# A change to a kernel

A Trainium2 kernel in raw Bass. Each change is traced through the code before it is run; then its result is given, and at the end why.

## The inputs

From the reference program:

~~~python
kernel_name = 'mk_xattn_ffn_d4_seqx_r8_e29c04'
~~~

The reference program's inputs, by name, type and shape:

~~~text
x: float32 [4, 512, 128]
ctx_1024: float32 [4, 77, 128]
mask_1x1xSxS2_fk1: float32 [1, 1, 512, 77]
mask_BxS2_bk1: bool [4, 77]
L0_xattn_Wq: float32 [128, 128]
L0_xattn_bq: float32 [128]
L0_xattn_Wk: float32 [128, 128]
L0_xattn_bk: float32 [128]
L0_xattn_Wv: float32 [128, 128]
L0_xattn_bv: float32 [128]
L0_xattn_Wo: float32 [128, 128]
L0_xattn_bo: float32 [128]
L0_ffn_gate_w: float32 [8, 128]
L0_ffn_w_up: float32 [8, 256, 128]
L0_ffn_w_down: float32 [8, 128, 256]
L0_ffn_expert_bias: float32 [8]
L1_xattn_Wq: float32 [128, 1024]
L1_xattn_Wkv: float32 [128, 2048]
L1_xattn_Wout: float32 [1024, 128]
L1_xattn_bout: float32 [128]
L1_ffn_gate_w: float32 [8, 128]
L1_ffn_gate_b: float32 [8]
L1_ffn_w1: float32 [8, 512, 128]
L1_ffn_b1: float32 [8, 512]
L1_ffn_w2: float32 [8, 128, 512]
L1_ffn_b2: float32 [8, 128]
L2_xattn_Wq: float32 [128, 1024]
L2_xattn_Wkv: float32 [128, 2048]
L2_xattn_Wo: float32 [1024, 128]
L2_xattn_bo: float32 [128]
L2_ffn_w1_w: float32 [512, 128]
L2_ffn_w1_s: float32 [512]
L2_ffn_w2_w: float32 [512, 128]
L2_ffn_w2_s: float32 [512]
L2_ffn_h1_w: float32 [512, 512]
L2_ffn_h1_s: float32 [512]
L2_ffn_h2_w: float32 [512, 512]
L2_ffn_h2_s: float32 [512]
L2_ffn_w3_w: float32 [128, 512]
L2_ffn_w3_s: float32 [128]
L3_xattn_Wq: float32 [128, 512]
L3_xattn_Wk: float32 [128, 512]
L3_xattn_Wv: float32 [128, 512]
L3_xattn_Wo: float32 [512, 128]
L3_xattn_bo: float32 [128]
L3_ffn_centroids: float32 [8, 128]
L3_ffn_w1: float32 [8, 128, 512]
L3_ffn_b1: float32 [8, 512]
L3_ffn_w2: float32 [8, 512, 128]
L3_ffn_b2: float32 [8, 128]
L3_ffn_gamma: float32 [8, 128]
L3_ffn_beta: float32 [8, 128]
~~~

## The kernel

This version passes the check below. Parts that the changes do not touch are left out, as marked.

~~~python
from contextlib import ExitStack
import numpy as np
import concourse.bass as bass
from concourse import mybir
F32 = mybir.dt.float32
F32R = mybir.dt.float32r
I32 = mybir.dt.int32
U32 = mybir.dt.uint32
U8 = mybir.dt.uint8
ALU = mybir.AluOpType
ACT = mybir.ActivationFunctionType
AX = mybir.AxisListType.X
P = 128
NT = 16
KEYS = 77
NB = 4
BK = NB * KEYS
NE = 8
EROWS = 2048 + P
SPARE = NE * EROWS
EPS = 1e-5
class Engine:
    def __init__(self, name, e, sem):
        self.name, self.e, self.sem, self.n, self.seen = name, e, sem, 0, {}
    def wait(self, *tokens):
        for t in tokens:
            if t is not None and self.seen.get(id(t[0]), 0) < t[1]:
                self.seen[id(t[0])] = t[1]
                self.e.wait_ge(*t)
    def do(self, fn, *tokens):
        self.wait(*tokens)
        self.n += 1
        fn(self.e).then_inc(self.sem, 1)
        return self.sem, self.n
    def quiet(self, fn, *tokens):
        self.wait(*tokens)
        fn(self.e)
class Dmas:
    def __init__(self, sems):
        self.sems, self.n = sems, 0
    def start(self, eng, fn, *tokens):
        k, r = self.n % len(self.sems), self.n // len(self.sems)
        self.n += 1
        sem = self.sems[k]
        if r:
            eng.wait((sem, 16 * r))
        eng.wait(*tokens)
        fn(eng.e).then_inc(sem, 16)
        return sem, 16 * (r + 1)
def program(nc, D, O):
    with ExitStack() as ctx:
        body(nc, ctx, D, O)
def body(nc, ctx, D, O):
    def sb(name, shape, dt=F32):
        return ctx.enter_context(nc.sbuf_tensor("s_" + name, shape, dt))
    def sem(name):
        return ctx.enter_context(nc.semaphore(name))
    pe, dve, act, pool, sp = (
        Engine(n, e, sem("done_" + n)) for n, e in (("pe", nc.tensor), ("dve", nc.vector), ("act", nc.scalar),
                                                    ("pool", nc.gpsimd), ("sp", nc.sync)))
    loads = {}
    load_sems = Dmas([sem(f"ld{i}") for i in range(72)])
# ... lines 63 to 68 left out
    bank = [ctx.enter_context(nc.psum_tensor(f"bank{i}", [P, 512], F32))[:, :] for i in range(8)]
    free = [None] * 8
    turn = {}
    def take(name, banks):
        k = turn.get(name, -1) + 1
        turn[name] = k
        return banks[k % len(banks)]
    top = [-(-nc.sbuf_base // 64) * 64]
    def put(name, shape, dt=F32, at=None):
        n = int(np.prod(shape[1:])) * (1 if dt == U8 else 4)
        o = top[0] if at is None else at
        if at is None:
            top[0] += -(-n // 32) * 32
        t = nc.alloc_sbuf_tensor_at("s_" + name, shape, dt, offset=o)
        return t[tuple(slice(None) for _ in shape)]
    x = put("x", [P, NT, P])
    xn = put("xn", [P, NT, P])
    ident = put("ident", [P, P])
    tri = put("tri", [P, P])
    ones = put("ones", [P, P])
    hmask = put("hmask", [P, 16])
    iota8 = put("iota8", [P, 8])
    iotar = put("iotar", [P, 16])
    iotaj = put("iotaj", [P, 39])
    ebase = put("ebase", [P, 8])
    ctxT = put("ctxT", [P, BK])
    b1T = put("b1T", [P, 32])
    b2bc = put("b2bc", [P, NE * P])
    gT = put("gT", [P, 3, 8])
    gb = put("gb", [P, 2, 8])
    bo = put("bo", [P, 4, P])
    bcol = put("bcol", [P, 3])
    s3bc = put("s3bc", [P, P])
    scol = put("scol", [P, 4, 4])
    gamT = put("gamT", [P, 8])
    betT = put("betT", [P, 8])
    mk0 = put("mk0", [P, 4, KEYS])
    mku = put("mku", [P, BK], U8)
    mk2 = put("mk2", [P, NB, KEYS])
    zero = put("zero", [P, P])
    stat = [put(f"stat{i}", [P, 16]) for i in range(9)]
    bsts = [put(f"bst{k}", [P, 4, 6]) for k in range(2)]
    bags = [put(f"bag{k}", [P, 4, 2]) for k in range(2)]
    nvs = [[put(f"nv{k}{i}", [P, 4]) for i in range(6)] for k in range(2)]
    ra = [put(f"ra{i}", [P, 4, 8]) for i in range(8)]
    m8 = put("m8", [P, 4, 8])
    i8 = put("i8", [P, 4, 8], U32)
    ixf = put("ixf", [P, 2, 4])
    OH = put("OH", [P, 2, NT, 8])
    POS = put("POS", [P, NT, 8])
    Sg = put("Sg", [P, 8])
    Eb = put("Eb", [P, 4, 8])
    slf = put("slf", [P, 2, 4])
    sli = put("sli", [P, 2, NT], I32)
    yli = put("yli", [P, 2, NT], I32)
    wgt = put("wgt", [P, 2, NT])
    ysf = put("ysf", [P, 2, NT])
    ytmp = put("ytmp", [P, NT, 8])
    cnt = put("cnt", [P, 8])
    cmp16 = put("cmp16", [P, 8, 16])
    cs = [put(f"cs{i}", [P, 16]) for i in range(4)]
    jt = [put(f"jt{i}", [P, 39, 8]) for i in range(3)]
    jf = [put(f"jf{i}", [P, 39]) for i in range(2)]
    je = put("je", [P, 40], I32)
    jr = put("jr", [P, 40], I32)
    tl = put("tl", [P, 8], I32)
    tlf = put("tlf", [P, 8])
    xb = [put(f"xb{i}", [P, P]) for i in range(2)]
    yg = [put(f"yg{i}", [P, P]) for i in range(8)]
    at_x = top[0]
    xq = put("xq", [P, 4, P])
    xT = [put(f"xT{i}", [P, 4, P]) for i in range(3)]
    moe1 = put("moe1", [P, 4096])
    moe2 = put("moe2", [P, 4096])
    arena = put("arena", [P, 5632])
    wk = put("wk", [P, 1024])
    wv = put("wv", [P, 1024])
    wqT = put("wqT", [P, 8, P])
    wo = put("wo", [P, 8, P])
    at_k = top[0]
    GM = put("GM", [P, 4, 512])
    VW = put("VW", [P, NB, 10, P])
    A = put("A", [P, NB, 16 * KEYS])
    at_s = top[0]
    S = [put(f"S{i}", [P, 16 * KEYS]) for i in range(3)]
    PT = [put(f"PT{i}", [P, 10, P]) for i in range(2)]
    xe = [put(f"xe{i}", [P, P]) for i in range(4)]
    xeT = [put(f"xeT{i}", [P, P]) for i in range(2)]
    yo = [put(f"yo{i}", [P, P]) for i in range(4)]
    Vbd = put("Vbd", [P, 16 * KEYS], at=at_s)
    VWT = put("VWT", [P, NB, 16 * KEYS], at=at_s)
    hs = [put(f"hs{i}", [P, 512], at=at_x + 2048 * i) for i in range(2)]
    hT = [put(f"hT{i}", [P, 512], at=at_x + 4096 + 2048 * i) for i in range(2)]
    at_a = at_s - 4 * NB * 16 * KEYS
    fa, fb = ([put(f"f{n}{i}", [P, 4, 512], at=at_a + 16384 * m + 8192 * i) for i in range(2)]
              for m, n in enumerate("ab"))
    ft = [put(f"ft{i}", [P, 512], at=at_a + 32768 + 2048 * i) for i in range(2)]
    xf = [put(f"xf{i}", [P, 4, P], at=at_k + 2048 * i) for i in range(4)]
    scratch = {}
    for L, nbk in (("L0", 39), ("L1", 23), ("L3", 23)):
        scratch[L] = (nc.dram_tensor(f"xs_{L}", [SPARE + P, P], F32, kind="Internal").ap(),
                      nc.dram_tensor(f"ys_{L}", [nbk * P, P], F32, kind="Internal").ap())
    def load(key, dst, src, *tokens, eng=None):
        loads[key] = load_sems.start(eng or sp, lambda e: e.dma_start(dst, src), *tokens)
    def v_loads(L, inner):
        load(L + "wv", wv[:, 0:inner], D[L + "_wv"], kw_free[0])
        load(L + "wo", wo[:, 0:inner // P, :], D[L + "_wo"], kw_free[0])
    def k_loads(L, inner, *wq_free):
        load(L + "wk", wk[:, 0:inner], D[L + "_wk"], kw_free[1])
        load(L + "wqT", wqT[:, 0:inner // P, :], D[L + "_wqT"], kw_free[1], *wq_free)
    load("ctxT", ctxT[:, :], D["ctxT"])
    load("L0wk", wk[:, 0:P], D["L0_wk"])
    load("bcol", bcol[:, :], D["bcol"])
    load("hmask", hmask[:, :], D["hmask"], eng=act)
    for g in range(4):
        load(f"x{g}", x[:, 4 * g:4 * g + 4, :], D["x"][:, 4 * g:4 * g + 4, :], eng=act if g % 2 else sp)
    load("ident", ident[:, :], D["ident"], eng=act)
    load("L0wv", wv[:, 0:P], D["L0_wv"])
    load("L0wqT", wqT[:, 0:1, :], D["L0_wq"])
    load("L0wo", wo[:, 0:1, :], D["L0_wo"])
    load("mk0", mk0[:, :, :], D["mk0"])
    load("mku", mku[:, :], D["mku"])
    for n, t in (("bo", bo), ("gT", gT), ("gb", gb), ("tri", tri), ("iota8", iota8), ("iotar", iotar),
                 ("iotaj", iotaj), ("ebase", ebase), ("s3bc", s3bc), ("scol", scol), ("gamT", gamT),
                 ("betT", betT)):
        load(n, t[tuple(slice(None) for _ in t.shape)], D[n])
    load("L0w1", arena[:, 0:2048], D["L0_w1"])
    load("L0w2", arena[:, 2048:4096], D["L0_w2"])
    load("L1w1", moe1[:, :], D["L1_w1"])
    load("L1w2", moe2[:, :], D["L1_w2"])
    load("L1b1T", b1T[:, :], D["L1_b1T"])
    load("L1b2", b2bc[:, :], D["L1_b2"])
    t_zero = pool.do(lambda e: e.memset(zero, 0.0))
    t_ones = pool.do(lambda e: e.memset(ones, 1.0))
    for c in cs:
        t_cs = pool.do(lambda e: e.memset(c, 0.0))
    spare_done = {}
    for L in ("L0", "L1", "L3"):
        spare_done[L] = misc_d.start(sp, lambda e: e.dma_start(scratch[L][0][SPARE:SPARE + P, :], zero), t_zero)
    t_sg0 = pool.do(lambda e: e.memset(Sg, 0.0))
    def mm(out, lhsT, rhs, start, stop):
        return lambda e: e.matmul(out, lhsT, rhs, start=start, stop=stop)
    def rep(ap, n, at):
        v = ap.unsqueeze(at)
        shape = list(v.shape)
        shape[at] = n
        return v.broadcast_to(shape)
    def flat(ap):
        return ap.rearrange("p a b -> p (a b)")
    def now(eng):
        return eng.sem, eng.n
    woven = []
    def tick(n=1, hurry=False):
        for _ in range(n):
            kinds = set()
            for entry in list(woven):
                if entry[2] in kinds:
                    continue
                kinds.add(entry[2])
                entry[1] -= 1
                if entry[1] <= 0 or hurry:
                    try:
                        entry[1] = next(entry[0]) or 1
                    except StopIteration:
                        woven.remove(entry)
    def drain(*gens):
        while woven and (not gens or any(e[0] in gens for e in woven)):
            tick(1, True)
    def weave(gen, kind="before"):
        woven.append([gen, 0, kind])
        return gen
    def run(gen, ticks=1):
        for _ in gen:
            tick(ticks)
    x_ready = [loads[f"x{g}"] for g in range(4) for _ in range(4)]
    xn_free = [[] for _ in range(4)]
    ln_last = [None, None]
    def layer_norm(src, dst, g, ready, out, k):
# ... lines 247 to 258 left out
        yield 6
        w = dve.do(lambda e: e.tensor_tensor(nv[3], nv[2], nv[2], ALU.mult), w)
        yield
        w = dve.do(lambda e: e.tensor_tensor(nv[4], nv[3], nv[0], ALU.mult), w)
        yield
        w = dve.do(lambda e: e.tensor_scalar(nv[3], nv[4], -0.5, 1.5, ALU.mult, ALU.add), w)
        yield
        w = dve.do(lambda e: e.tensor_tensor(nv[5], nv[2], nv[3], ALU.mult), w)
        yield
        for t in range(4):
            w2 = dve.do(lambda e: e.tensor_scalar(dst(4 * g + t), src(4 * g + t), bag[:, t, 0:1],
                                                  nv[5][:, t:t + 1], ALU.subtract, ALU.mult), w, *xn_free[g])
            if t % 2:
                yield
        xn_free[g] = []
        ln_last[k] = w2
        out["ln"] = w2
        yield 10
    xT_free = [None, None, None]
    xq_free = [None]
    def transposed(src, g, ready, dst, dst_free, out):
        b = take("T", (4, 5))
        for t in range(4):
            w = pe.do(lambda e: e.transpose(bank[b][:, P * t:P * t + P], src(4 * g + t), ident),
                      ready, loads["ident"], free[b])
        xn_free[g].append(w)
        w = act.do(lambda e: e.activation(flat(dst), bank[b], ACT.Copy), w, *dst_free)
        free[b] = w
        out["T"] = w
        yield 8
    a_free = [()]
    kw_free = [None, None]
    gm_free = [None]
    KB = (0, 1, 2, 3)
    s_free = [None] * 3
    pt_free = [None] * 2
    def vw_out(b, n, ts, done, cols, on_dve=False):
        def copy(dst, src):
            if on_dve:
                return dve.do(lambda e: e.tensor_copy(dst, src), done, *a_free[0])
            return act.do(lambda e: e.activation(dst, src, ACT.Copy), done, *a_free[0])
        full = [t for t in ts if P * t + P <= cols]
        if full:
            w = copy(flat(VW[:, n, full[0]:full[-1] + 1, :]),
                     bank[b][:, P * (full[0] % 4):P * (full[-1] % 4) + P])
        for t in ts:
            if t not in full:
                m = cols - P * t
                w = copy(VW[0:m, n, t, :], bank[b][0:m, P * (t % 4):P * (t % 4) + P])
        free[b] = w
        return w
    def kside0(out):
        b = take("K", KB)
        w = pe.do(mm(bank[b][:, 0:BK], wk[:, 0:P], ctxT, True, True), loads["L0wk"], loads["ctxT"])
        w = dve.do(lambda e: e.tensor_scalar(GM[:, 0, 0:BK], bank[b][:, 0:BK], bcol[:, 1:2], float(8 ** -0.5),
                                             ALU.add, ALU.mult), w, loads["bcol"])
        free[b] = w
        yield
        hm = rep(hmask, KEYS, 2)
        for n in range(NB):
            wa = dve.do(lambda e: e.tensor_tensor(
                A[:, n, :].rearrange("p (h k) -> p h k", k=KEYS),
                rep(GM[:, 0, KEYS * n:KEYS * n + KEYS], 16, 1), hm, ALU.mult), w, loads["hmask"])
            out["A", n] = [wa]
            yield
        b = take("K", KB)
        w = pe.do(mm(bank[b][:, 0:BK], wv[:, 0:P], ctxT, True, True), loads["L0wv"], free[b])
        w = act.do(lambda e: e.activation(GM[:, 1, 0:BK], bank[b][:, 0:BK], ACT.Identity, bias=bcol[:, 2:3]), w)
        free[b] = w
        yield
        used = None
        for n in range(NB):
            w2 = pool.do(lambda e: e.tensor_tensor(
                Vbd.rearrange("p (h k) -> p h k", k=KEYS),
                rep(GM[:, 1, KEYS * n:KEYS * n + KEYS], 16, 1), hm, ALU.mult), w, used, loads["hmask"])
            yield
            for q in range(3):
                b = take("K", KB)
                ts = list(range(4 * q, min(4 * q + 4, 10)))
                for t in ts:
                    m = min(P, 16 * KEYS - P * t)
                    used = pe.do(mm(bank[b][0:m, P * (t % 4):P * (t % 4) + P], Vbd[:, P * t:P * t + m],
                                    wo[:, 0, :], True, True), w2, free[b], loads["L0wo"])
                out["V", n] = [vw_out(b, n, ts, used, 16 * KEYS)]
                yield
        gm_free[0] = kw_free[0] = kw_free[1] = used
        s_free[0] = used
    def kside(L, nh, out, v, gone=()):
        scale = float(64 ** -0.5)
        cols = nh * KEYS
        nt = -(-cols // P)
        slot_free = [gm_free[0]] * 4
        ws = {0: [None, None], 1: [None, None]}
        def products(q):
            left, right, ln, rn = ((wv, wo, "wv", "wo"), (wk, wqT, "wk", "wqT"))[v]
            bs = [take("K", KB), take("K", KB)]
            for p in range(4 * q, 4 * q + 4):
                for r in range(2):
                    w = pe.do(mm(bank[bs[r]][:, P * (p % 4):P * (p % 4) + P],
                                 left[64 * r:64 * r + 64, P * p:P * p + P], right[64 * r:64 * r + 64, p, :],
                                 True, True), loads[L + ln], loads[L + rn], free[bs[r]])
            k = 2 * (q % 2)
            wd = dve.do(lambda e: e.tensor_copy(GM[:, k, :], bank[bs[0]]), w, slot_free[k])
            free[bs[0]] = wd
            w = act.do(lambda e: e.activation(GM[:, k + 1, :], bank[bs[1]], ACT.Copy), w, slot_free[k + 1])
            free[bs[1]] = w
            return wd, w
        def fold(h, done):
            slot = 2 * (h // 8 % 2) + h % 2
            m = P * (h // 2 % 4)
            b = take("K", KB)
            w = pe.do(mm(bank[b][:, 0:BK], GM[:, slot, m:m + P], ctxT, True, True), free[b], done[h % 2])
            slot_free[slot] = w
            d = (VWT, A)[v][:, :, h * KEYS:(h + 1) * KEYS]
            sc = (1.0, scale)[v]
            ready = (gone, a_free[0])[v]
            src = bank[b][:, 0:BK].rearrange("p (n k) -> p n k", k=KEYS)
            if h % 2:
                w = act.do(lambda e: e.activation(d, src, ACT.Copy, scale=sc), w, *ready)
            else:
                w = dve.do(lambda e: e.tensor_scalar(d, src, sc, None, ALU.mult), w, *ready)
            ws[v][h % 2] = w
            free[b] = w
        done = {}
        for q in range(nh // 8 + 1):
            if q < nh // 8:
                done[q] = products(q)
                yield
            if q:
                for h in range(8 * q - 8, 8 * q):
                    fold(h, done[q - 1])
                    yield
        gm_free[0] = kw_free[v] = now(pe)
        if v:
            for n in range(NB):
                out["A", n] = ws[1]
            return
        k = 0
        for n in range(NB):
            for q in range(-(-nt // 4)):
                b = take("K", KB)
                ts = list(range(4 * q, min(4 * q + 4, nt)))
                for t in ts:
                    m = min(P, cols - P * t)
                    w = pe.do(lambda e: e.transpose(bank[b][0:m, P * (t % 4):P * (t % 4) + P],
                                                    VWT[:, n, P * t:P * t + m], ident), *ws[0], free[b])
                out["V", n] = vw_out(b, n, ts, w, cols, k % 2)
                k += 1
                yield
            out["V", n] = now(act), now(dve)
        for i in range(3):
            s_free[i] = w
        for i in range(2):
            pt_free[i] = w
# ... lines 413 to 416 left out
    GROUPS = {"L0": [(0, 6), (6, 12), (12, 16)], "L1": [(0, 6), (6, 10), (10, 16)],
              "L2": [(0, 6), (6, 12), (12, 16)], "L3": [(0, 6), (6, 8)]}
    BY_ROW = {"L0": 6, "L1": 10, "L2": 16, "L3": 6}
    def att_scores(L, nh, T, k, xt_ready, out):
        i = T.i
        s, C, r0 = T.s, nh * KEYS, BY_ROW[L]
        sm, nm = stat[3 + s], stat[s]
        lhs = xT[k][:, i % 4, :]
        T.e = []
        for (h0, h1) in GROUPS[L]:
            b = take("S", (0, 1, 2, 3))
            c0, c1, n = h0 * KEYS, h1 * KEYS, h1 - h0
            w = pe.do(mm(bank[b][:, 0:c1 - c0], lhs, A[:, T.n, c0:c1], True, True), xt_ready, free[b],
                      *out["A", T.n])
            src = bank[b][:, 0:c1 - c0].rearrange("p (h k) -> p h k", k=KEYS)
            dst = S[s][:, c0:c1].rearrange("p (h k) -> p h k", k=KEYS)
            if L == "L2":
                w = dve.do(lambda e: e.scalar_tensor_tensor(dst, src, -5.0, rep(mk2[:, T.n, :], n, 1),
                                                            ALU.max, ALU.min), w, t_mk2, s_free[s])
                free[b] = w
                T.e.append(act.do(lambda e: e.activation(S[s][:, c0:c1], S[s][:, c0:c1], ACT.Exp), w))
                tick()
                yield
                continue
            if L == "L0":
                w = dve.do(lambda e: e.tensor_tensor(dst, src, rep(mk0[:, i % 4, :], n, 1), ALU.add),
                           w, t_mk0, s_free[s])
                free[b] = w
                src = dst
                tick()
            wm = dve.do(lambda e: e.tensor_reduce(nm[:, h0:h1], src, AX, ALU.max, negate=True), w, st_free[s])
            tick()
            if h0 < r0:
                w = dve.do(lambda e: e.tensor_tensor(dst, src, rep(nm[:, h0:h1], KEYS, 2), ALU.add), wm, s_free[s])
                T.e.append(act.do(lambda e: e.activation(S[s][:, c0:c1], S[s][:, c0:c1], ACT.Exp), w))
                tick()
            else:
                for h in range(h0, h1):
                    a = slice(h * KEYS, h * KEYS + KEYS)
                    w = act.do(lambda e: e.activation(S[s][:, a], src[:, h - h0, :], ACT.Exp,
                                                      bias=nm[:, h:h + 1], accum_out=sm[:, h:h + 1]),
                               wm, s_free[s], st_free[s])
                    if h % 2:
                        tick()
                T.e.append(w)
            if L != "L0":
                free[b] = w
            yield
        xT_free[k] = now(pe)
    def att_norm(L, nh, T):
        s, C, r0 = T.s, nh * KEYS, BY_ROW[L]
        v = S[s][:, 0:C].rearrange("p (h k) -> p h k", k=KEYS)
        w = dve.do(lambda e: e.tensor_reduce(stat[3 + s][:, 0:r0], v[:, 0:r0, :], AX, ALU.add), *T.e, st_free[s])
        tick()
        w = dve.do(lambda e: e.reciprocal(stat[6 + s][:, 0:nh], stat[3 + s][:, 0:nh]), w)
        w = pool.do(lambda e: e.tensor_tensor(v, v, rep(stat[6 + s][:, 0:nh], KEYS, 2), ALU.mult), w)
        st_free[s] = w
        T.p = w
        tick()
    def att_transpose(L, nh, T):
        i, s, C = T.i, T.s, nh * KEYS
        nt = -(-C // P)
        k = i % 2
        T.xb = pool.do(lambda e: e.tensor_tensor(xb[k], x[:, i, :], bo[:, int(L[1]), :], ALU.add), x_ready[i],
                       loads["bo"], xb_free[k])
        T.pt = []
        for q in range(-(-nt // 4)):
            b = take("T", (4, 5))
            ts = list(range(4 * q, min(4 * q + 4, nt)))
            for t in ts:
                m = min(P, C - P * t)
                w = pe.do(lambda e: e.transpose(bank[b][0:m, P * (t % 4):P * (t % 4) + P],
                                                S[s][:, P * t:P * t + m], ident), T.p, free[b])
            full = [t for t in ts if P * t + P <= C]
            if full:
                dst = flat(PT[k][:, full[0]:full[-1] + 1, :])
                src = bank[b][:, P * (full[0] % 4):P * (full[-1] % 4) + P]
                wc = act.do(lambda e: e.activation(dst, src, ACT.Copy), w, pt_free[k])
            for t in ts:
                if t not in full:
                    m = C - P * t
                    wc = act.do(lambda e: e.activation(PT[k][0:m, t, :],
# ... lines 499 to 501 left out
            free[b] = wc
            s_free[s] = w
            tick()
            yield
    def att_out(L, nh, T, out):
        i, C = T.i, nh * KEYS
        nt = -(-C // P)
        k = i % 2
        b = 6
        for t in range(nt):
            m = min(P, C - P * t)
            w = pe.do(mm(bank[b][:, 0:P], PT[k][0:m, t, :], VW[0:m, T.n, t, :], t == 0, t == nt - 1),
                      free[b], T.pt[t // 4], *out["V", T.n])
            if t % 4 == 3:
                tick()
        pt_free[k] = w
        T.pv = w
    def att_add(T):
        i, k, b = T.i, T.i % 2, 6
        w = dve.do(lambda e: e.tensor_tensor(x[:, i, :], bank[b][:, 0:P], xb[k], ALU.add), T.pv, T.xb)
        free[b] = w
        xb_free[k] = w
        x_ready[i] = w
        tick()
    route = {"last": None, "eb": None, "sg": t_sg0, "sent": [], "oh": None, "w": None}
    def routing(L, layer, topk, g, out):
        R = route
# ... lines 529 to 587 left out
        free[b] = wpos
# ... lines 589 to 614 left out
    def schedule(L, topk, nbk, out):
        R = route
# ... lines 617 to 619 left out
        free[b] = w
# ... lines 621 to 642 left out
        w2 = dve.do(lambda e: e.tensor_tensor(c, rep(ij, 8, 2), rep(cum, nbk, 1), ALU.is_lt), w)
# ... lines 644 to 667 left out
        for k in range(topk):
            w7 = dve.do(lambda e: e.tensor_tensor(ytmp, POS, OH[:, k, :, :], ALU.mult), w7)
            yield
            w7 = dve.do(lambda e: e.tensor_reduce(ysf[:, k, :], ytmp, AX, ALU.add), w7)
# ... lines 672 to 678 left out
    def experts(L, nbk, w1, w2, hid, out, needed):
        R = route
        nh = hid // P
        xs, ys = scratch[L]
        ET = mybir.EngineType
        eng_type = {"pe": ET.PE, "dve": ET.DVE, "act": ET.Activation}
        rows, T, EV = {}, {}, {}
        stored = out["stored"] = []
        gone = [now(e) for e in (pe, dve, act, pool)]
        sp.wait(out["row"], *R["sent"], *out["tails"], spare_done[L], *gone)
        for e in (dve, act):
            e.wait(*gone)
        R["sent"] = []
        def load_block(j):
            k = blk["n"] % 4
            blk["n"] += 1
            v = nc.values_load(jr[0:1, j:j + 1], engines=[ET.SP], min_val=0, max_val=SPARE,
                               skip_runtime_bounds_check_because="by construction")
            rows[j] = k, blk_in.start(sp, lambda e: e.dma_start(xe[k], xs[bass.ds(v, P), :]), bfree["xe"][k])
        def expert_of(eng, j):
            eng.wait(out["expert"])
            EV[eng.name, j] = nc.values_load(je[0:1, j:j + 1], engines=[eng_type[eng.name]], min_val=0,
                                             max_val=NE - 1, skip_runtime_bounds_check_because="by construction")
        def stage1(j):
            k, w = rows[j]
            b = take("BX", (6, 7))
            w = pe.do(lambda e: e.transpose(bank[b][:, 0:P], xe[k], ident), w, free[b])
            bfree["xe"][k] = w
            q = j % 2
            if L == "L3":
                expert_of(dve, j)
                v = EV["dve", j]
                w = dve.do(lambda e: e.tensor_scalar(xeT[q], bank[b][:, 0:P], gamT[:, bass.ds(v, 1)],
                                                     betT[:, bass.ds(v, 1)], ALU.mult, ALU.add),
                           w, bfree["xeT"][q], *needed)
            else:
# ... lines 715 to 717 left out
        def stage2(j):
            q = j % 2
            expert_of(pe, j)
            b = take("BH", (0, 1))
            w = pe.do(lambda e: e.matmul(bank[b][:, 0:hid], xeT[q], w1[:, bass.ds(EV["pe", j] * hid, hid)],
                                         start=True, stop=True), T[j], free[b], *needed)
            bfree["xeT"][q] = w
            if L == "L0":
                w = act.do(lambda e: e.activation(hs[q][:, 0:hid], bank[b][:, 0:hid], ACT.Relu), w, bfree["hs"][q])
            else:
# ... lines 728 to 730 left out
        def stage3(j):
            q = j % 2
            b = take("BT", (2, 3))
            for t in range(nh):
                w = pe.do(lambda e: e.transpose(bank[b][:, P * t:P * t + P], hs[q][:, P * t:P * t + P], ident),
                          T[j], free[b])
            bfree["hs"][q] = w
            if L == "L0":
                w = act.do(lambda e: e.activation(hT[q][:, 0:hid], bank[b][:, 0:hid], ACT.Square), w,
                           bfree["hT"][q])
            else:
                expert_of(act, j)
                wr = w
                for t in range(nh):
                    w = act.do(lambda e: e.activation(
                        hT[q][:, P * t:P * t + P], bank[b][:, P * t:P * t + P], ACT.Relu,
                        bias=b1T[:, bass.ds(EV["act", j] * 4 + t, 1)]), wr, bfree["hT"][q], *needed)
            free[b] = w
            T[j] = w
        def stage4(j):
            q = j % 2
            b = take("BY", (4, 5))
            for t in range(nh):
                w = pe.do(lambda e: e.matmul(bank[b][:, 0:P], hT[q][:, P * t:P * t + P],
                                             w2[:, bass.ds(EV["pe", j] * hid + P * t, P)],
                                             start=(t == 0), stop=(t == nh - 1)), T[j], free[b])
            bfree["hT"][q] = w
            k = j % 4
            if L == "L0":
                w = dve.do(lambda e: e.tensor_copy(yo[k], bank[b][:, 0:P]), w, bfree["yo"][k])
            else:
                if ("dve", j) not in EV:
                    expert_of(dve, j)
                w = dve.do(lambda e: e.tensor_tensor(yo[k], bank[b][:, 0:P], b2bc[:, bass.ds(EV["dve", j] * P, P)],
# ... lines 765 to 787 left out
    def collect(L, g, topk, out, extra=None):
        ys = scratch[L][1]
        got = []
        for t in range(4):
            for c in range(topk):
                k = yg_n[0] % 8
                yg_n[0] += 1
                got.append((4 * g + t, c, k, gath.start(pool, lambda e: e.indirect_dma_start(
                    yg[k], None, ys, bass.IndirectOffsetOnAxis(ap=yli[:, c, 4 * g + t:4 * g + t + 1], axis=0)),
                    out["place"], *out["stored"], yg_free[k])))
                yield 2
        yield 3
        for i, c, k, wg in got:
            if L == "L1":
                w = dve.do(lambda e: e.tensor_tensor(x[:, i, :], x[:, i, :], yg[k], ALU.add), wg, x_ready[i])
            else:
                w = dve.do(lambda e: e.scalar_tensor_tensor(x[:, i, :], yg[k], wgt[:, c, i:i + 1], x[:, i, :],
                                                            ALU.mult, ALU.add), wg, extra, x_ready[i])
            yg_free[k] = w
            x_ready[i] = w
            yield
        route["w"] = w
    xt = lambda i: x[:, i, :]
    xnt = lambda i: xn[:, i, :]
    t_mk0 = dve.do(lambda e: e.tensor_scalar(mk0, mk0, -1e9, None, ALU.mult), loads["mk0"])
    w = dve.do(lambda e: e.tensor_copy(flat(mk2), mku), loads["mku"])
    t_mk2 = dve.do(lambda e: e.tensor_scalar(mk2, mk2, 10.0, -5.0, ALU.mult, ALU.add), w)
    def before(L, g, out, first=None):
        if first:
            yield from first(g)
        yield from layer_norm(xt, xnt, g, x_ready[4 * g:4 * g + 4], out, 0)
        if L != "L0":
            yield from transposed(xnt, g, out["ln"], xT[g % 2], [xT_free[g % 2]], out)
            return
        yield from transposed(xnt, g, out["ln"], xq, [xq_free[0]], out)
        b = take("T", (4, 5))
        w = pe.do(mm(bank[b], wqT[:, 0, :], flat(xq), True, True), out["T"], loads["L0wqT"], free[b])
        xq_free[0] = w
        w = act.do(lambda e: e.activation(flat(xT[g % 2]), bank[b], ACT.Identity, bias=bcol[:, 0:1]),
                   w, loads["bcol"], xT_free[g % 2])
        free[b] = w
        out["T"] = w
        yield 2
    def after_route(L, layer, topk):
        def go(g):
            out = {}
            yield from layer_norm(xt, xnt, g, x_ready[4 * g:4 * g + 4], out, 1)
            yield from transposed(xnt, g, out["ln"], xT[2], [xT_free[2]], out)
            if L == "L3":
                w = out["ln"]
                for t in range(4):
                    i = 4 * g + t
                    x_ready[i] = pool.do(lambda e: e.tensor_tensor(x[:, i, :], x[:, i, :], xn[:, i, :], ALU.add),
                                         w, x_ready[i])
                    yield
                xn_free[g].append(x_ready[4 * g + 3])
                yield from layer_norm(xnt, xnt, g, [w], out, 1)
            yield from routing(L, layer, topk, g, out)
        return go
    def attention(L, nh, kv, first, after, group0):
        Ts = {}
        made = {0: group0}
        gens = {}
        for s in range(NT + 4):
            if s % 4 == 0 and s // 4 + 1 < 4:
                g = s // 4 + 1
                made[g] = {}
                gens[g] = weave(before(L, g, made[g], first))
            if s < NT and s // 4 in gens:
                drain(gens[s // 4])
            if s < NT:
                T = Ts[s] = Tile()
                T.i, T.n, T.s = s, s // 4, s % 3
                scores = att_scores(L, nh, T, T.n % 2, made[T.n]["T"], kv)
            else:
                scores = iter(())
            turned = att_transpose(L, nh, Ts[s - 2]) if 0 <= s - 2 < NT else iter(())
            next(scores, None)
            if 0 <= s - 1 < NT:
                att_norm(L, nh, Ts[s - 1])
            if 0 <= s - 4:
                att_add(Ts[s - 4])
                if (s - 4) % 4 == 3:
                    weave(after((s - 4) // 4), "after")
            next(turned, None)
            next(scores, None)
            next(turned, None)
            next(scores, None)
            if 0 <= s - 3 < NT:
                att_out(L, nh, Ts[s - 3], kv)
            for _ in turned:
                pass
            for _ in scores:
                pass
        a_free[0] = [now(pe)]
    nc.scalar.preload_act_table_set("natural_log_exp_and_others")
    kv, g0 = {}, {}
    weave(before("L0", 0, g0))
    run(kside0(kv))
    drain()
    v_loads("L1", 1024)
    attention("L0", 16, kv, None, after_route("L0", 0, 2), g0)
    k_loads("L1", 1024, xq_free[0])
    sched = {}
    weave(schedule("L0", 2, 39, sched), "after")
    kv = {}
    run(kside("L1", 16, kv, 1), 2)
    k_loads("L2", 1024)
    drain()
    experts("L0", 39, arena[:, 0:2048], arena[:, 2048:4096], 256, sched, [loads["L0w1"], loads["L0w2"]])
    experts_done = now(pe)
    wsq = dve.do(lambda e: e.tensor_tensor(wgt, wgt, wgt, ALU.mult), sched["place"])
    def first1(g):
        return collect("L0", g, 2, sched, wsq)
    def from_experts(L, first, kv):
        g0 = {}
        weave(before(L, 0, g0, first))
        run(kside(L, 16, kv, 0, [now(e) for e in (pe, dve, act, pool)]), 2)
        drain()
        return g0
    g0 = from_experts("L1", first1, kv)
    v_loads("L2", 1024)
    o = 0
    for n, c in (("w1", 512), ("w2", 512), ("h1", 2048), ("h2", 2048), ("w3", 512)):
        load("L2" + n, arena[:, o:o + c], D["L2_" + n], experts_done, x_ready[3])
        o += c
    attention("L1", 16, kv, first1, after_route("L1", 1, 1), g0)
    sched1 = {}
    weave(schedule("L1", 1, 23, sched1), "after")
    kv = {}
    run(kside("L2", 16, kv, 1), 2)
    k_loads("L3", 512)
    drain()
    experts("L1", 23, moe1, moe2, 512, sched1, [loads[n] for n in ("L1w1", "L1w2", "L1b1T", "L1b2")])
    last = [now(pe), now(act), now(dve)]
    def first2(g):
        return collect("L1", g, 1, sched1)
    g0 = from_experts("L2", first2, kv)
    v_loads("L3", 512)
    last.append(x_ready[3])
    for n, t in (("w1", moe1), ("w2", moe2)):
        for c in range(0, 4096, 1024):
            load(f"L3{n}{c}", t[:, c:c + 1024], D["L3_" + n][:, c:c + 1024], *last)
    load("L3b1T", b1T, D["L3_b1T"], *last)
    load("L3b2", b2bc, D["L3_b2"], *last)
    fx = [{} for _ in range(4)]
    def for_ffn(g):
        yield from layer_norm(xt, xnt, g, x_ready[4 * g:4 * g + 4], fx[g], 1)
        yield from transposed(xnt, g, fx[g]["ln"], xf[g], [gm_free[0]], fx[g])
    attention("L2", 16, kv, first2, for_ffn, g0)
    drain()
    def ffn():
        gone = [now(e) for e in (pe, act, dve, pool)]
        O1, O2, O3, O4, O5 = 0, 512, 1024, 3072, 5120
        FB = (0, 1, 2, 3)
# ... lines 943 to 945 left out
        def up(g, ws):
            q2 = g % 2
            for o in range(4):
                b = take("F", FB)
                w = pe.do(mm(bank[b], arena[:, O1 + P * o:O1 + P * o + P], flat(xf[g]), True, True),
                          fx[g]["T"], free[b], loads["L2w1"])
                q = o % 2
                w = act.do(lambda e: e.activation(ft[q], bank[b], ACT.Silu, scale=scol[:, 0, o:o + 1]),
                           w, loads["scol"], ft_free[q])
                free[b] = w
                b = take("F", FB)
                w2 = pe.do(mm(bank[b], arena[:, O2 + P * o:O2 + P * o + P], flat(xf[g]), True, True), free[b],
                           loads["L2w2"])
                w = dve.do(lambda e: e.scalar_tensor_tensor(fa[q2][:, o, :], bank[b], scol[:, 1, o:o + 1], ft[q],
                                                            ALU.mult, ALU.mult), w, w2)
                free[b] = w
                ft_free[q] = w
                ws[o] = w
        def mid(src, dst, off, sc, wn, g, ws):
            q2 = g % 2
            new = {}
            for o in range(4):
                b = take("F", FB)
                for kk in range(4):
                    w = pe.do(mm(bank[b], arena[:, off + 512 * kk + P * o:off + 512 * kk + P * o + P],
                                 src[q2][:, kk, :], kk == 0, kk == 3), free[b], ws[kk], loads[wn])
                w = act.do(lambda e: e.activation(dst[q2][:, o, :], bank[b], ACT.Gelu, scale=scol[:, sc, o:o + 1]),
# ... lines 973 to 976 left out
        def down(g, ws):
            for t in range(4):
                i = 4 * g + t
                b = take("FY", (6, 7))
                for kk in range(4):
                    w = pe.do(mm(bank[b][:, 0:P], fa[g % 2][:, kk, P * t:P * t + P],
                                 arena[:, O5 + P * kk:O5 + P * kk + P], kk == 0, kk == 3),
                              free[b], ws[kk], loads["L2w3"])
                q = t % 2
                w = dve.do(lambda e: e.tensor_tensor(xb[q], bank[b][:, 0:P], s3bc, ALU.mult), w,
                           loads["s3bc"], xb_free[q])
                free[b] = w
                w = pool.do(lambda e: e.tensor_tensor(x[:, i, :], x[:, i, :], xb[q], ALU.add), w, x_ready[i])
                xb_free[q] = w
                x_ready[i] = w
# ... lines 992 to 1003 left out
    l3 = [loads[n] for n in ("L3b1T", "L3b2", *(f"L3w{i}{c}" for i in (1, 2) for c in range(0, 4096, 1024)))]
    kv, g0 = {}, {}
    weave(before("L3", 0, g0))
    run(kside("L3", 8, kv, 1), 2)
    run(kside("L3", 8, kv, 0, [now(e) for e in (pe, dve, act, pool)]), 2)
    drain()
    nc.scalar.preload_act_table_set("natural_log_exp_and_others")
    attention("L3", 8, kv, None, after_route("L3", 2, 1), g0)
    sched3 = {}
    weave(schedule("L3", 1, 23, sched3), "after")
    drain()
    experts("L3", 23, moe1, moe2, 512, sched3, [*l3, loads["gamT"], loads["betT"]])
    w = act.do(lambda e: e.activation(ysf[:, 0, :], wgt[:, 0, :], ACT.Exp, scale=-1.0), sched3["place"])
    w = dve.do(lambda e: e.tensor_scalar_add(ysf[:, 1, :], ysf[:, 0, :], 1.0), w)
    wal = dve.do(lambda e: e.reciprocal(wgt[:, 0, :], ysf[:, 1, :]), w)
    for g in range(4):
        run(collect("L3", g, 1, sched3, wal))
        outs.start(sp, lambda e: e.dma_start(O["out"][:, 4 * g:4 * g + 4, :], x[:, 4 * g:4 * g + 4, :]),
                   *x_ready[4 * g:4 * g + 4])
# ... lines 1023 to 1027 left out
def kernel(**inputs):
# ... lines 1029 to 1032 left out
    I = {k: _np.asarray(v) for k, v in inputs.items()}
    def cols(w):
        k, n = w.shape
        return w.reshape(k // 128, 128, n).transpose(1, 0, 2)
    def flat(w):
        return w.reshape(w.shape[0], -1)
    def wide(v):
        return _np.broadcast_to(v.reshape(1, -1), (128, v.size))
    f4 = _np.float32
    A = {}
    A["x"] = I["x"].reshape(16, 128, 128).transpose(1, 0, 2)
    A["ctxT"] = I["ctx_1024"].reshape(308, 128).T
    A["mk0"] = I["mask_1x1xSxS2_fk1"].reshape(4, 128, 77).transpose(1, 0, 2)
    A["mku"] = wide(I["mask_BxS2_bk1"])
    p = _np.arange(128)
    A["ident"] = _np.eye(128, dtype=f4)
    A["tri"] = (p[:, None] < p[None, :]).astype(f4)
    A["hmask"] = (p[:, None] // 8 == _np.arange(16)[None, :]).astype(f4)
    A["iota8"] = wide(_np.arange(8, dtype=f4))
    A["iotar"] = wide(128 * _np.arange(16, dtype=f4))
# ... lines 1053 to 1057 left out
    for L, o in (("L1", "Wout"), ("L2", "Wo")):
# ... lines 1059 to 1084 left out
    arrays, D = {}, {}
    for name, a in A.items():
        a = _np.ascontiguousarray(a)
        arrays["in_" + name] = a
        D[name] = nc.dram_tensor("in_" + name, a.shape, _mybir.dt.from_np(a.dtype), kind="ExternalInput").ap()
    out = nc.dram_tensor("out_0", (128, 16, 128), _mybir.dt.float32, kind="ExternalOutput").ap()
# ... lines 1091 to 1095 left out
~~~

## The check

Each version is built for the chip and then run in the instruction-level simulator with its race detector on. The run must end, and the outputs must be finite and agree with the reference within bounds. A version can fail by a data race, a semaphore race, a deadlock, NaN or inf, wrong values, a read of memory that it has not written, or a refusal by the build. The simulator fills memory that was never written with NaN and refuses most reads of bytes that still belong to an earlier tile.

## Change 1, to the kernel above

~~~diff
--- before.py
+++ after.py
@@ -138,6 +138,7 @@
     at_x = top[0]
     xq = put("xq", [P, 4, P])
     xT = [put(f"xT{i}", [P, 4, P]) for i in range(3)]
+    at_m = top[0]
     moe1 = put("moe1", [P, 4096])
     moe2 = put("moe2", [P, 4096])
     arena = put("arena", [P, 5632])
@@ -155,7 +156,7 @@
     xe = [put(f"xe{i}", [P, P]) for i in range(4)]
     xeT = [put(f"xeT{i}", [P, P]) for i in range(2)]
     yo = [put(f"yo{i}", [P, P]) for i in range(4)]
-    Vbd = put("Vbd", [P, 16 * KEYS], at=at_s)
+    Vbd = [put(f"Vbd{i}", [P, 16 * KEYS], at=at_m + 64 * KEYS * i) for i in range(2)]
     VWT = put("VWT", [P, NB, 16 * KEYS], at=at_s)
     hs = [put(f"hs{i}", [P, 512], at=at_x + 2048 * i) for i in range(2)]
     hT = [put(f"hT{i}", [P, 512], at=at_x + 4096 + 2048 * i) for i in range(2)]
@@ -194,8 +195,6 @@
         load(n, t[tuple(slice(None) for _ in t.shape)], D[n])
     load("L0w1", arena[:, 0:2048], D["L0_w1"])
     load("L0w2", arena[:, 2048:4096], D["L0_w2"])
-    load("L1w1", moe1[:, :], D["L1_w1"])
-    load("L1w2", moe2[:, :], D["L1_w2"])
     load("L1b1T", b1T[:, :], D["L1_b1T"])
     load("L1b2", b2bc[:, :], D["L1_b2"])
     t_zero = pool.do(lambda e: e.memset(zero, 0.0))
@@ -307,42 +306,44 @@
                 w = copy(VW[0:m, n, t, :], bank[b][0:m, P * (t % 4):P * (t % 4) + P])
         free[b] = w
         return w
-    def kside0(out):
+    def kside0(out, then):
+        hm = rep(hmask, KEYS, 2)
         b = take("K", KB)
         w = pe.do(mm(bank[b][:, 0:BK], wk[:, 0:P], ctxT, True, True), loads["L0wk"], loads["ctxT"])
-        w = dve.do(lambda e: e.tensor_scalar(GM[:, 0, 0:BK], bank[b][:, 0:BK], bcol[:, 1:2], float(8 ** -0.5),
-                                             ALU.add, ALU.mult), w, loads["bcol"])
-        free[b] = w
-        yield
-        hm = rep(hmask, KEYS, 2)
+        wk_ = dve.do(lambda e: e.tensor_scalar(GM[:, 0, 0:BK], bank[b][:, 0:BK], bcol[:, 1:2], float(8 ** -0.5),
+                                               ALU.add, ALU.mult), w, loads["bcol"])
+        free[b] = wk_
+        b = take("K", KB)
+        w = pe.do(mm(bank[b][:, 0:BK], wv[:, 0:P], ctxT, True, True), loads["L0wv"], free[b])
+        wv_ = act.do(lambda e: e.activation(GM[:, 1, 0:BK], bank[b][:, 0:BK], ACT.Identity, bias=bcol[:, 2:3]),
+                     w, loads["bcol"])
+        free[b] = wv_
+        yield
+        used = [None, None]
+        out["n"] = 0
+        b = 7
         for n in range(NB):
             wa = dve.do(lambda e: e.tensor_tensor(
                 A[:, n, :].rearrange("p (h k) -> p h k", k=KEYS),
-                rep(GM[:, 0, KEYS * n:KEYS * n + KEYS], 16, 1), hm, ALU.mult), w, loads["hmask"])
+                rep(GM[:, 0, KEYS * n:KEYS * n + KEYS], 16, 1), hm, ALU.mult), wk_, loads["hmask"])
             out["A", n] = [wa]
             yield
-        b = take("K", KB)
-        w = pe.do(mm(bank[b][:, 0:BK], wv[:, 0:P], ctxT, True, True), loads["L0wv"], free[b])
-        w = act.do(lambda e: e.activation(GM[:, 1, 0:BK], bank[b][:, 0:BK], ACT.Identity, bias=bcol[:, 2:3]), w)
-        free[b] = w
-        yield
-        used = None
-        for n in range(NB):
-            w2 = pool.do(lambda e: e.tensor_tensor(
-                Vbd.rearrange("p (h k) -> p h k", k=KEYS),
-                rep(GM[:, 1, KEYS * n:KEYS * n + KEYS], 16, 1), hm, ALU.mult), w, used, loads["hmask"])
-            yield
+            wb = pool.do(lambda e: e.tensor_tensor(
+                Vbd[n % 2].rearrange("p (h k) -> p h k", k=KEYS),
+                rep(GM[:, 1, KEYS * n:KEYS * n + KEYS], 16, 1), hm, ALU.mult), wv_, used[n % 2], loads["hmask"])
+            yield 8
             for q in range(3):
-                b = take("K", KB)
                 ts = list(range(4 * q, min(4 * q + 4, 10)))
                 for t in ts:
                     m = min(P, 16 * KEYS - P * t)
-                    used = pe.do(mm(bank[b][0:m, P * (t % 4):P * (t % 4) + P], Vbd[:, P * t:P * t + m],
-                                    wo[:, 0, :], True, True), w2, free[b], loads["L0wo"])
-                out["V", n] = [vw_out(b, n, ts, used, 16 * KEYS)]
-                yield
-        gm_free[0] = kw_free[0] = kw_free[1] = used
-        s_free[0] = used
+                    w = pe.do(mm(bank[b][0:m, P * (t % 4):P * (t % 4) + P], Vbd[n % 2][:, P * t:P * t + m],
+                                 wo[:, 0, :], True, True), wb, free[b], loads["L0wo"])
+                out["V", n] = [vw_out(b, n, ts, w, 16 * KEYS)]
+                yield 4
+            used[n % 2] = w
+            out["n"] = n + 1
+        gm_free[0] = kw_free[0] = kw_free[1] = w
+        then()
     def kside(L, nh, out, v, gone=()):
         scale = float(64 ** -0.5)
         cols = nh * KEYS
@@ -855,6 +856,8 @@
                 gens[g] = weave(before(L, g, made[g], first))
             if s < NT and s // 4 in gens:
                 drain(gens[s // 4])
+            while s < NT and ("A", s // 4) not in kv:
+                tick(1, True)
             if s < NT:
                 T = Ts[s] = Tile()
                 T.i, T.n, T.s = s, s // 4, s % 3
@@ -873,6 +876,8 @@
             next(scores, None)
             next(turned, None)
             next(scores, None)
+            while 0 <= s - 3 < NT and (("V", (s - 3) // 4) not in kv or (L == "L0" and kv["n"] <= (s - 3) // 4)):
+                tick(1, True)
             if 0 <= s - 3 < NT:
                 att_out(L, nh, Ts[s - 3], kv)
             for _ in turned:
@@ -883,9 +888,13 @@
     nc.scalar.preload_act_table_set("natural_log_exp_and_others")
     kv, g0 = {}, {}
     weave(before("L0", 0, g0))
-    run(kside0(kv))
-    drain()
-    v_loads("L1", 1024)
+    def more_loads():
+        v_loads("L1", 1024)
+        load("L1w1", moe1, D["L1_w1"], kw_free[0])
+        load("L1w2", moe2, D["L1_w2"], kw_free[0])
+    weave(kside0(kv, more_loads), "key")
+    while ("A", 0) not in kv or "T" not in g0:
+        tick(1, True)
     attention("L0", 16, kv, None, after_route("L0", 0, 2), g0)
     k_loads("L1", 1024, xq_free[0])
     sched = {}
~~~

### Trace

1. Hunks in the diff's order.
 - `at_m = top[0]` names the byte offset where `moe1` starts.
 - `Vbd` becomes two tiles at `at_m + 64 * KEYS * i` instead of one at `at_s`.
 - The loads `L1w1` and `L1w2` leave the opening load list.
 - `kside0(out, then)` does both K and V projections first. It then makes A and V per `n`, on fixed bank 7, with longer yields. It sets `out["n"]`, drops `s_free[0] = used`, and ends with `then()`.
 - `attention` gains two `while` loops that tick until `("A", n)` and V exist.
 - The start-up `run(kside0(kv)); drain(); v_loads(...)` becomes `weave(kside0(kv, more_loads), "key")` plus a `while` that stops on `("A", 0)` and `"T"`. `more_loads` holds the moved loads.

2. `Vbd` placement. One tile is 16*77*4 = 4928 bytes, and 64*77 = 4928, so the two tiles take 0..4928 and 4928..9856 of `moe1`, which has 16384. They do not overlap each other and stay inside `moe1`. Could the `L1w1` load overwrite them early? It waits on `kw_free[0]`, set to `w`, the last PE matmul over `Vbd`. Matmuls complete in program order, and each one waited for the Pool write `wb`. The load is therefore behind all Vbd traffic.

3. `Vbd` double buffering: n=0 writes slot 0 with `used[0]` None; n=1 writes slot 1; n=2 writes slot 0 after `used[0]`, the last matmul of n=0; n=3 likewise on slot 1. The reuse is ordered. The removed `s_free[0] = used` protected S0 from the old overlay at `at_s`; Vbd no longer lies there, so nothing is lost. `VWT` stays at `at_s` and is written later behind `gone`.

4. Projections. The K product goes to bank 0 and the V product to bank 1; DVE writes `GM[:,0]`, ACT writes `GM[:,1]`. The A writes wait on `wk_`, the Vbd writes on `wv_`. The ACT bias read now has its own `loads["bcol"]` token. These close.

5. Bank 7. In `kside0` each group of at most four matmuls waits on `free[7]`, and `vw_out` sets `free[7]` before the yield, so the generator never holds the bank across a yield. Does another generator hold bank 7 across one? The bank choice and the yields around `free[b] = wpos` in `routing` are left out, and likewise in `schedule`. This stays open and is not used.

6. The wait loops in `attention`. At s=7, `(s - 3) // 4` is 1, so ticking goes on until `kv["n"]` exceeds 1; at s=15 it needs 4. `out["n"] = 4` is followed by the `kw_free` settings and `then()` with no yield between, so `kw_free` is set before `k_loads`. For later layers, `kv` is already complete, so those loops fall through. No Python loop spins on an empty `woven` list, since `kside0` stays woven until it provides the keys.

7. The start-up loop. The removed `drain()` ran `before("L0", 0, g0)` to its end. The new condition is `while ("A", 0) not in kv or "T" not in g0`. Who first writes `g0["T"]`? For L0, `before` calls `transposed(xnt, g, out["ln"], xq, [xq_free[0]], out)`. That generator does `out["T"] = w` and then `yield 8`. At that point `w` is the ACT copy into `xq`, not into `xT`.

8. What remains in the generator after that yield? It is `pe.do(mm(bank[b], wqT[:, 0, :], flat(xq), ...))`, then the ACT write `e.activation(flat(xT[g % 2]), bank[b], ACT.Identity, ...)`, then the second `out["T"] = w`. None is emitted when the key `"T"` first appears. `("A", 0)` is present by the second resumption of `kside0`, long before, because the layer norm has many yields. The `while` therefore exits right after the tick in which `transposed` yields 8, with that entry's counter at 8.

9. Does anything between there and the first score finish the projection? `attention` at s=0 weaves `before` for g=1, so `gens` holds only key 1. `if s < NT and s // 4 in gens` tests 0 and is false, so there is no drain. The new `while s < NT and ("A", s // 4) not in kv` is false, so there is no tick. `att_scores(L, nh, T, T.n % 2, made[T.n]["T"], kv)` takes the xq token as `xt_ready`, with k = 0. Then `next(scores, None)` runs.

10. The first group (0, 6) emits `pe.do(mm(bank[b][:, 0:462], lhs, A[:, 0, 0:462], True, True), xt_ready, ...)` with `lhs = xT[0][:, 0, :]`, before any `tick()`. Was `xT[0]` written under another name? It lies at `at_x + 2048`. The overlay there is `hs[1]`, first written in `experts`, after this attention; no opening load or memset touches `xT`. The bytes have never been written. This matmul reads them in every schedule, because the projection comes later on the same PE queue.

11. Follow it on. Group 0 makes ticks 1 to 3 and group 1 makes ticks 4 to 8. On the eighth tick the projection is emitted, after group 1 has also read unwritten `xT[0]`. The ACT write waits for the projection matmul, which is behind those reads on PE, so that write-after-read is ordered. Group 2 then emits its matmul with the old `xt_ready`, a value bound when the generator was created. PE has no wait on the new ACT write of `xT[0]`, so a data race follows as well.

12. Could a wait hang instead? Every wait names a token from an instruction emitted earlier in the Python order, so no cycle forms.

13. Weighing. The certain and earliest fault is the first L0 score matmul reading `xT[0]` before its only producer, because the stop test accepts the intermediate `"T"`. The unordered read by group 2 comes later, and NaN in the scores is a consequence of the same read. The forecast is a failure by a read of never-written memory, with the race and NaN as the next possible labels.

Verdict before the run: it reads memory that it has not written, or goes out of bounds (chance of passing: 4 in 100).

### Result

The version read memory that it had not written, or went out of bounds.

~~~text
RuntimeError: Attempt to read data for sbuf tensor s_xT0_146 (id: 103) accessed memory that's uninitialized
~~~

## Trying a fix

Steps 7 to 10 found this. The message's `s_xT0_146` is `xT[0]`, read as `lhs` by the first L0 score matmul. The loop stops at the interim `"T"`. The repair must finish `before("L0", 0, g0)` first; later groups already get this from `drain(gens[s // 4])`.

~~~diff
--- before.py
+++ after.py
@@ -888,5 +888,5 @@
     nc.scalar.preload_act_table_set("natural_log_exp_and_others")
     kv, g0 = {}, {}
-    weave(before("L0", 0, g0))
+    start0 = weave(before("L0", 0, g0))
     def more_loads():
         v_loads("L1", 1024)
@@ -894,6 +894,7 @@
         load("L1w2", moe2, D["L1_w2"], kw_free[0])
     weave(kside0(kv, more_loads), "key")
-    while ("A", 0) not in kv or "T" not in g0:
+    while ("A", 0) not in kv:
         tick(1, True)
+    drain(start0)
     attention("L0", 16, kv, None, after_route("L0", 0, 2), g0)
     k_loads("L1", 1024, xq_free[0])
~~~

`drain(start0)` ends only once the generator is exhausted, so `xT[0]` is written and `made[0]["T"]` is the final ACT token before the scores bind it. `kside0` keeps advancing under its own kind and stays woven if unfinished. The remaining risk is bank 7: the left-out routing may hold it across a yield, but `kside0` should finish before routing starts, after s=7. Another fault hidden by the early stop is possible, but less likely than a pass. Chance of passing: 87 in 100.

The patched version passed the check.

The pass confirms that the fault is gone and that none it hid shows in the check; the patched version was not run on a chip. The patch cures the fault: the first scores wait for the projection's own token. It gives up only a little freedom, since `drain(start0)` also hurries `kside0` while it runs. The forecast's bank 7 remark rests partly on left-out routing lines. The printed lines show no other place to mend.

## Why change 1 failed

The rule is that a key alone may end a wait only if its first setting already stands for the product that the consumer reads; a producer must be issued before its reader. It comes from the code. Before the change, the full `drain()` after `run(kside0(kv))` ensured this. The Trainium skill's TensorE page says that matmuls start in program order, so a chip would form the first scores from stale SBUF bytes too (not run).

The trace in hindsight. The forecast before the run was right, and steps 7 to 10 decided it. The recounts hold: each Vbd tile is 4928 bytes, and ticks 3 and then 5 bring the projection on the eighth. Step 11 also named a race for the third score group, which the failing run did not reach; the patched version lacks it, because its `xt_ready` is the ACT token of the `xT` write. Step 5 left bank 7 open on left-out lines of `routing` and `schedule`; the patched version's pass settles it for the checker only. The message confirms step 10's claim that nothing had written `xT[0]` by that read.

To carry over. When a full drain of a generator is replaced by a loop that waits for a dictionary key, list every place that sets the key and check that the first one is the final product the consumer reads, or that something else finishes the generator before the read.
